# A change to a kernel

A Trainium2 kernel in Tile for eight cores. Each change is traced through the code before it is run; then its result is given, and at the end why.

## The reference

~~~python
import numpy as np
import jax
import jax.numpy as jnp
def _softmax(x, axis=-1):
    return jax.nn.softmax(x, axis=axis)
def _gelu(x):
    return jax.nn.gelu(x, approximate=True)
def _silu(x):
    return jax.nn.silu(x)
def _sigmoid(x):
    return jax.nn.sigmoid(x)
def _layernorm(x, axis=-1, eps=1e-5):
    m = jnp.mean(x, axis=axis, keepdims=True)
    v = jnp.var(x, axis=axis, keepdims=True)
    return (x - m) / jnp.sqrt(v + eps)
def _scatter_add(tgt, idx, src, axis=0):
    return tgt.at[idx].add(src)
def _segment_sum(src, seg, n):
    return jax.ops.segment_sum(src, seg, n)
kernel_name = 'mk_adj_preln_d2_adj_64_eb52b3'
def setup_float32(seed: int = 0):
    np.random.seed(seed)
    _w = jnp.asarray
    def _rec_inputs():
        import jax
        import jax.numpy as jnp
        _gk = jax.random.key(0)
        x = -0.006082 + 1.001 * jax.random.normal(jax.random.fold_in(_gk, 1), (128, 128, 64), jnp.float32)
        _a = jax.random.bernoulli(jax.random.fold_in(_gk, 2), 0.0625, (128, 128, 128))
        _a = jnp.logical_or(_a, jnp.swapaxes(_a, -1, -2))
        _a = jnp.logical_or(_a, jnp.eye(128, dtype=bool))
        _af = _a.astype(jnp.float32)
        _af = _af * jax.random.uniform(jax.random.fold_in(_gk, 3), (128, 128, 128), jnp.float32, 0.05, 4.42607)
        adj = _af
        return x, adj
    x, adj = _rec_inputs()
    def _L0_gnn_setup():
        import jax, jax.numpy as jnp
        import numpy as np
        key = jax.random.key(0)
        ks = jax.random.split(key, 6)
        B, N, F, H, O = (2, 512, 64, 192, 64)
        x = jax.random.normal(ks[0], (B, N, F), dtype=jnp.float32)
        adj = jax.random.normal(ks[1], (B, N, N), dtype=jnp.float32)
        W1 = jax.random.normal(ks[2], (2 * F, H), dtype=jnp.float32) * (1.0 / np.sqrt(2 * F))
        b1 = jax.random.normal(ks[3], (H,), dtype=jnp.float32) * 0.02
        W2 = jax.random.normal(ks[4], (H, O), dtype=jnp.float32) * (1.0 / np.sqrt(H))
        b2 = jax.random.normal(ks[5], (O,), dtype=jnp.float32) * 0.02
        return {'x': x, 'adj': adj, 'W1': W1, 'b1': b1, 'W2': W2, 'b2': b2}
    _L0_gnn_all = _L0_gnn_setup()
    _L0_gnn_in = {k: v for k, v in _L0_gnn_all.items() if k in ('W1', 'b1', 'W2', 'b2', )}
    del _L0_gnn_all
    def _L1_gnn_setup():
        import jax, jax.numpy as jnp
        import numpy as np
        B, N, F_IN, F_OUT = (32, 2048, 64, 64)
        key = jax.random.key(0)
        k1, k2, k3 = jax.random.split(key, 3)
        vertices = jax.random.normal(k1, (B, N, F_IN), dtype=jnp.float32)
        g_mat = jax.random.uniform(k2, (B, N, N), dtype=jnp.float32)
        W = jax.random.normal(k3, (F_OUT, F_IN), dtype=jnp.float32) * (1.0 / np.sqrt(F_IN))
        return {'vertices': vertices, 'g_mat': g_mat, 'W': W}
    _L1_gnn_all = _L1_gnn_setup()
    _L1_gnn_in = {k: v for k, v in _L1_gnn_all.items() if k in ('W', )}
    del _L1_gnn_all
    return {
        "x": x,
        "adj": adj,
        "L0_gnn_W1": _L0_gnn_in["W1"],
        "L0_gnn_b1": _L0_gnn_in["b1"],
        "L0_gnn_W2": _L0_gnn_in["W2"],
        "L0_gnn_b2": _L0_gnn_in["b2"],
        "L1_gnn_W": _L1_gnn_in["W"],
    }
def reference_float32(x, adj, L0_gnn_W1, L0_gnn_b1, L0_gnn_W2, L0_gnn_b2, L1_gnn_W):
    import jax
    import jax.numpy as jnp
    def _L0_gnn_ref(x, adj, W1, b1, W2, b2):
        import jax, jax.numpy as jnp
        import numpy as np
        F = x.shape[-1]
        mask = (adj > 0.0).astype(x.dtype)
        W1a, W1b = (W1[:F], W1[F:])
        xj_proj = x @ W1a
        diff = x[:, :, None, :] - x[:, None, :, :]
        h = jax.nn.relu(xj_proj[:, :, None, :] + diff @ W1b + b1)
        hm = jnp.einsum('bjkh,bjk->bjh', h, mask)
        deg = jnp.sum(mask, axis=-1)
        return hm @ W2 + deg[..., None] * b2
    def _L1_gnn_ref(vertices, g_mat, W):
        import jax, jax.numpy as jnp
        import numpy as np
        B, N, F_IN, F_OUT = (32, 2048, 64, 64)
        agg = jnp.einsum('bnm,bmf->bnf', g_mat, vertices)
        out = jnp.einsum('bnf,of->bno', agg, W)
        return out
    h = jnp.maximum(_layernorm(x, axis=-1), 0.0)
    x = x + _L0_gnn_ref(h, adj, L0_gnn_W1, L0_gnn_b1, L0_gnn_W2, L0_gnn_b2)
    h = jnp.maximum(_layernorm(x, axis=-1), 0.0)
    x = x + _L1_gnn_ref(h, adj, L1_gnn_W)
    return x
_drawn_inputs = setup_float32
def setup_float32(seed=0):
    import zlib
    import numpy as np
    out = dict(_drawn_inputs(seed))
    spreads = {}
    factors = {}
    for name, (base, spread) in spreads.items():
        noise = np.random.default_rng([zlib.crc32(name.encode()), seed]).standard_normal(out[name].shape)
        drawn = base * np.exp(spread * noise) if base else spread * noise
        out[name] = jnp.asarray(drawn.astype(out[name].dtype))
    for name, factor in factors.items():
        out[name] = (out[name] * factor).astype(out[name].dtype)
    return out
def setup_inputs():
    return {k: jnp.asarray(v).astype(jnp.bfloat16) for k, v in setup_float32(0).items()}
def reference(**inputs):
    out = reference_float32(**{k: v.astype(jnp.float32) for k, v in inputs.items()})
    return jax.tree.map(lambda v: v.astype(jnp.bfloat16), out)
~~~

## The kernel

This version passes the check below.

~~~python
from contextlib import ExitStack
import concourse.bass as bass
from concourse import mybir
from concourse.masks import make_identity, make_upper_triangular
BF = mybir.dt.bfloat16
F32 = mybir.dt.float32
ALU = mybir.AluOpType
ACTF = mybir.ActivationFunctionType
NG = 16
F = 64
H = 192
T0 = 34
CHUNK = 8
def input_shard_spec():
    s = ("core_a", "core_b", "hbm")
    return {"x": (s, None, None), "adj": (s, None, None)}
def kernel(tc, ins, outs):
    nc = tc.nc
    x, adj, out = ins["x"], ins["adj"], outs[0]
    w1, b1, w2, b2, wl1 = (ins[k] for k in ("L0_gnn_W1", "L0_gnn_b1", "L0_gnn_W2", "L0_gnn_b2", "L1_gnn_W"))
    with ExitStack() as es:
        cst = es.enter_context(tc.sbuf_pool(name="cst", bufs=1))
        wk = es.enter_context(tc.sbuf_pool(name="wk", bufs=2))
        ev = es.enter_context(tc.sbuf_pool(name="ev", bufs=3))
        pg = es.enter_context(tc.psum_pool(name="pg", bufs=2))
        pa = es.enter_context(tc.psum_pool(name="pa", bufs=2))
        pm = es.enter_context(tc.psum_pool(name="pm", bufs=2))
        X = [cst.tile([128, 4, F], BF, name=f"X{q}") for q in range(4)]
        A = [cst.tile([128, 4, 128], BF, name=f"A{q}") for q in range(4)]
        for q in range(4):
            (nc.scalar if q < 2 else nc.sync).dma_start(out=A[q][:], in_=adj[4 * q : 4 * q + 4].rearrange("g j k -> j g k"))
            nc.sync.dma_start(out=X[q][:], in_=x[4 * q : 4 * q + 4].rearrange("g j f -> j g f"))
        ident = cst.tile([128, 128], BF, name="ident")
        make_identity(nc, ident[:])
        tri = cst.tile([128, 128], BF, name="tri")
        make_upper_triangular(nc, tri[:])
        RC = cst.tile([128, 512], BF, name="RC")
        nc.vector.memset(RC[:], 0.0)
        W1a = cst.tile([128, H], BF, name="W1a")
        W1b = cst.tile([128, H], BF, name="W1b")
        W2t = cst.tile([128, F], BF, name="W2t")
        W2s = cst.tile([64, F], BF, name="W2s")
        W2bd = cst.tile([128, 128], BF, name="W2bd")
        Wn = cst.tile([128, 128], BF, name="Wn")
        b2r = cst.tile([128, 2, F], BF, name="b2r")
        b1c = cst.tile([128, 2], BF, name="b1c")
        nc.vector.memset(W2bd[:], 0.0)
        nc.vector.memset(Wn[:], 0.0)
        for p in (0, 64):
            nc.gpsimd.dma_start(out=W1a[p : p + 64, :], in_=w1[0:64, :])
            nc.gpsimd.dma_start(out=W1b[p : p + 64, :], in_=w1[64:128, :])
            nc.gpsimd.dma_start(out=RC[p : p + 64, 3 * p : 3 * p + H], in_=w1[64:128, :])
            nc.gpsimd.dma_start(out=W2bd[p : p + 64, p : p + 64], in_=w2[128:192, :])
            nc.gpsimd.dma_start(out=Wn[p : p + 64, p : p + 64], in_=wl1[:, :])
            nc.gpsimd.dma_start(out=b1c[p : p + 64, 1:2], in_=b1[128:192].unsqueeze(1))
            nc.gpsimd.dma_start(out=b2r[:, p // 64, :], in_=b2[:].unsqueeze(0).broadcast_to([128, F]))
        nc.gpsimd.dma_start(out=W2t[:], in_=w2[0:128, :])
        nc.gpsimd.dma_start(out=W2s[:], in_=w2[128:192, :])
        nc.gpsimd.dma_start(out=b1c[:, 0:1], in_=b1[0:128].unsqueeze(1))
        b1f = cst.tile([128, 2], F32, name="b1f")
        nc.vector.tensor_copy(b1f[:], b1c[:])
        epsc = cst.tile([128, 1], F32, name="epsc")
        nc.vector.memset(epsc[:], 1e-5)
        o128 = cst.tile([128, 128], BF, name="o128")
        nc.vector.memset(o128[:], 1.0 / 128.0)
        one = cst.tile([128, 1], BF, name="one")
        nc.vector.memset(one[:], 1.0)
        LA = cst.tile([128, 384], BF, name="LA")
        nc.vector.memset(LA[:], 0.0)
        for p in (0, 64):
            nc.vector.tensor_tensor(LA[p : p + 64, 2 * p : 2 * p + 128], W1a[p : p + 64, 0:128], W1b[p : p + 64, 0:128], op=ALU.add)
            nc.vector.tensor_tensor(LA[p : p + 64, 256 + p : 320 + p], W1a[p : p + 64, 128:192], W1b[p : p + 64, 128:192], op=ALU.add)
        pw = pm.tile([128, 256], BF, name="pw", tag="mp")
        nc.tensor.transpose(pw[:, 0:128], W1b[:, 0:128], ident[:])
        nc.tensor.transpose(pw[0:64, 128:256], W1b[:, 128:192], ident[:])
        W1bT = cst.tile([128, 256], BF, name="W1bT")
        nc.vector.tensor_copy(W1bT[:, 0:128], pw[:, 0:128])
        nc.vector.tensor_copy(W1bT[0:64, 128:256], pw[0:64, 128:256])
        pv = pm.tile([128, F], F32, name="pv", tag="mp")
        nc.tensor.matmul(pv[:], lhsT=W1bT[:, 0:128], rhs=W2t[:], start=True, stop=False)
        nc.tensor.matmul(pv[:], lhsT=W1bT[0:64, 128:256], rhs=W2s[:], start=False, stop=True)
        for p in (0, 64):
            nc.vector.tensor_scalar(RC[p : p + 64, 384 + p : 448 + p], pv[p : p + 64, :], -1.0, None, op0=ALU.mult)
        pwt = pm.tile([128, 128], BF, name="pwt", tag="mp")
        nc.tensor.transpose(pwt[:], Wn[:], ident[:])
        WTbd = cst.tile([128, 128], BF, name="WTbd")
        nc.vector.tensor_copy(WTbd[:], pwt[:])
        adjT = [cst.tile([128, 512], BF, name=f"adjT{q}") for q in range(4)]
        mkT = [cst.tile([128, 512], BF, name=f"mkT{q}") for q in range(4)]
        rk = [cst.tile([128, 512], BF, name=f"rk{q}") for q in range(4)]
        ne = [cst.tile([128, 4], F32, name=f"ne{q}") for q in range(4)]
        hn = [cst.tile([128, 4, F], BF, name=f"hn{q}") for q in range(4)]
        G = {}
        def layernorm_stats(xin, n, tag):
            st = wk.tile([128, n, 6], F32, name=f"st{tag}")
            mv = wk.tile([128, n, 2], F32, name=f"mv{tag}")
            for g in range(n):
                nc.vector.bn_stats(out=st[:, g, :], in_=xin[:, g, :])
                nc.vector.bn_aggr(out=mv[:, g, :], in_=st[:, g, :])
            sd = wk.tile([128, n], F32, name=f"sd{tag}")
            nc.scalar.activation(sd[:], mv[:, :, 1], ACTF.Sqrt, bias=epsc[:])
            rs = wk.tile([128, n], F32, name=f"rs{tag}")
            nc.vector.reciprocal(rs[:], sd[:])
            return mv, rs
        def quad_prep(q):
            pt = pm.tile([128, 512], BF, name="pt", tag="mp")
            for g in range(4):
                nc.tensor.transpose(pt[:, g * 128 : (g + 1) * 128], A[q][:, g, :], ident[:])
            nc.scalar.activation(adjT[q][:], pt[:], ACTF.Copy)
            nc.vector.tensor_scalar(mkT[q][:], adjT[q][:], 0.0, None, op0=ALU.is_gt)
            pr = pm.tile([128, 512], F32, name="pr", tag="mp")
            nc.tensor.matmul(pr[:], lhsT=tri[:], rhs=mkT[q][:], start=True, stop=True)
            nc.vector.tensor_tensor(rk[q][:], pr[:], mkT[q][:], op=ALU.mult)
            pd = pm.tile([128, 4], F32, name="pd", tag="mp")
            for g in range(4):
                nc.tensor.matmul(pd[:, g : g + 1], lhsT=mkT[q][:, g * 128 : (g + 1) * 128], rhs=one[:], start=(g == 0), stop=True, skip_group_check=True)
            nc.vector.tensor_scalar(ne[q][:], pd[:], float(T0), float(-T0), op0=ALU.min, op1=ALU.add)
            mv, rs = layernorm_stats(X[q], 4, "a")
            xm = wk.tile([128, 4, F], F32, name="xm")
            nc.gpsimd.tensor_tensor(xm[:], X[q][:], mv[:, :, 0:1].broadcast_to([128, 4, F]), op=ALU.subtract)
            nc.gpsimd.tensor_tensor(hn[q][:], xm[:], rs[:].unsqueeze(2).broadcast_to([128, 4, F]), op=ALU.mult)
        def quad_slots(q):
            G[q] = wk.tile([128, T0, 512], BF, name="G")
            for t in range(T0):
                nc.vector.tensor_scalar(G[q][:, t, :], rk[q][:], float(t + 1), None, op0=ALU.is_equal)
        def pair_prep(p):
            q, o = p // 2, (p % 2) * 2
            ph = pm.tile([128, 128], BF, name="ph", tag="mp")
            nc.tensor.transpose(ph[:], hn[q][:, o : o + 2, :].rearrange("p g f -> p (g f)"), ident[:])
            hT = wk.tile([128, 128], BF, name="hT")
            nc.vector.tensor_scalar(hT[:], ph[:], 0.0, None, op0=ALU.max)
            pc = pm.tile([128, 512], F32, name="pc", tag="mp")
            nc.tensor.matmul(pc[:], lhsT=hT[:], rhs=RC[:], start=True, stop=False, skip_group_check=True)
            nc.tensor.matmul(pc[:, 384:512], lhsT=o128[:], rhs=b2r[:].rearrange("p a f -> p (a f)"), start=False, stop=True, skip_group_check=True)
            C = wk.tile([128, 512], BF, name="C")
            nc.scalar.activation(C[:], pc[:], ACTF.Copy)
            pat = pm.tile([128, 384], F32, name="pat", tag="mp")
            for i in range(3):
                nc.tensor.matmul(pat[:, i * 128 : (i + 1) * 128], lhsT=LA[:, i * 128 : (i + 1) * 128], rhs=hT[:], start=True, stop=True, skip_group_check=True)
            aT = wk.tile([128, 384], BF, name="aT")
            nc.scalar.activation(aT[:, 0:256], pat[:, 0:256], ACTF.Identity, bias=b1f[:, 0:1])
            nc.scalar.activation(aT[:, 256:384], pat[:, 256:384], ACTF.Identity, bias=b1f[:, 1:2])
            ra = wk.tile([128, 384], BF, name="ra")
            nc.vector.tensor_scalar(ra[:], aT[:], 0.0, None, op0=ALU.max)
            return C, aT, ra
        def pair_main(p, C, aT, ra):
            q, o = p // 2, (p % 2) * 2
            acc = pa.tile([128, 512], F32, name="acc")
            mm = nc.tensor.matmul
            kw = dict(skip_group_check=True)
            for g in range(2):
                mm(acc[:, g * F : (g + 1) * F], lhsT=mkT[q][:, (o + g) * 128 : (o + g + 1) * 128], rhs=C[:, 384 + g * F : 448 + g * F], start=(g == 0), stop=False, **kw)
            mm(acc[:, 128:192], lhsT=ra[:, 0:128], rhs=W2t[:], start=False, stop=False, **kw)
            mm(acc[:, 192:256], lhsT=ra[:, 128:256], rhs=W2t[:], start=False, stop=False, **kw)
            mm(acc[:, 128:256], lhsT=ra[:, 256:384], rhs=W2bd[:], start=False, stop=True, **kw)
            for t0 in range(0, T0, CHUNK):
                n = min(CHUNK, T0 - t0)
                for kind in range(3):
                    gp = pg.tile([128, CHUNK, 128], F32, name="gp")
                    for u in range(0, n, 4):
                        m = min(4, n - u)
                        def gsl(g):
                            return G[q][:, t0 + u : t0 + u + m, (o + g) * 128 : (o + g + 1) * 128]
                        if kind < 2:
                            mm(gp[:, u : u + m, :], lhsT=C[:, kind * H : kind * H + 128], rhs=gsl(kind), start=True, stop=True, **kw)
                        else:
                            mm(gp[0:64, u : u + m, :], lhsT=C[:, 128:192], rhs=gsl(0), start=True, stop=True, **kw)
                            mm(gp[64:128, u : u + m, :], lhsT=C[:, 320:384], rhs=gsl(1), start=True, stop=True, **kw)
                    ab = aT[:, kind * 128 : (kind + 1) * 128].unsqueeze(1).broadcast_to([128, n, 128])
                    R = ev.tile([128, CHUNK, 128], BF, name="R")
                    E = ev.tile([128, CHUNK, 128], BF, name="E")
                    nc.scalar.activation(E[:, 0:n, :], gp[:, 0:n, :], ACTF.Copy)
                    nc.vector.tensor_tensor(R[:, 0:n, :], E[:, 0:n, :], ab, op=ALU.max)
                    last = t0 + n >= T0
                    for u in range(n):
                        if kind < 2:
                            mm(acc[:, kind * F : (kind + 1) * F], lhsT=R[:, u, :], rhs=W2t[:], start=False, stop=False, **kw)
                        else:
                            mm(acc[:, 0:128], lhsT=R[:, u, :], rhs=W2bd[:], start=False, stop=(last and u == n - 1), **kw)
            return acc
        def pair_tail(p, acc, E8, cc):
            q, o = p // 2, (p % 2) * 2
            t1 = wk.tile([128, 2, F], F32, name="t1")
            for g in range(2):
                nc.vector.scalar_tensor_tensor(t1[:, g, :], acc[:, 128 + g * F : 192 + g * F], ne[q][:, o + g : o + g + 1], X[q][:, o + g, :], op0=ALU.mult, op1=ALU.add)
            x2 = wk.tile([128, 2, F], F32, name="x2")
            nc.vector.tensor_tensor(x2[:], acc[:, 0:128].rearrange("p (g f) -> p g f", g=2), t1[:], op=ALU.add)
            mv, rs = layernorm_stats(x2, 2, "b")
            xm2 = wk.tile([128, 2, F], F32, name="xm2")
            nc.vector.tensor_tensor(xm2[:], x2[:], mv[:, :, 0:1].broadcast_to([128, 2, F]), op=ALU.subtract)
            h2 = wk.tile([128, 2, F], BF, name="h2")
            nc.vector.scalar_tensor_tensor(h2[:], xm2[:], 0.0, rs[:].unsqueeze(2).broadcast_to([128, 2, F]), op0=ALU.max, op1=ALU.mult)
            pg2 = pm.tile([128, 128], F32, name="pg2", tag="mp")
            for g in range(2):
                nc.tensor.matmul(pg2[g * 64 : g * 64 + 64, :], lhsT=h2[:, g, :], rhs=adjT[q][:, (o + g) * 128 : (o + g + 1) * 128], start=True, stop=True, skip_group_check=True)
            agT = wk.tile([128, 128], BF, name="agT")
            nc.scalar.activation(agT[:], pg2[:], ACTF.Copy)
            po = pm.tile([128, 128], F32, name="po", tag="mp")
            nc.tensor.matmul(po[:], lhsT=agT[:], rhs=WTbd[:], start=True, stop=True)
            y = wk.tile([128, 2, F], BF, name="y")
            nc.vector.tensor_tensor(y[:], po[:].rearrange("p (g f) -> p g f", g=2), x2[:], op=ALU.add)
            cc.remote_dma_broadcast_einops(E8[:], y[:], remote_sem=cc.sems[p], repeat="R p g f -> S p R g f")
        E8 = [cst.tile([128, 8, 2, F], BF, name=f"E8_{p}") for p in range(8)]
        ov = out.rearrange("(r g) j f -> j r g f", r=8)
        with tc.collective(replica_groups=[list(range(8))], shared_outs=[e[:] for e in E8], sems=8) as cc:
            quad_prep(0)
            quad_slots(0)
            pp = pair_prep(0)
            for p in range(8):
                if p % 2 == 0 and p < 6:
                    quad_prep(p // 2 + 1)
                nxt = pair_prep(p + 1) if p < 7 else None
                if p % 2 == 0 and p < 6:
                    quad_slots(p // 2 + 1)
                acc = pair_main(p, *pp)
                pair_tail(p, acc, E8[p], cc)
                pp = nxt
            for p in range(8):
                cc.wait_inc(cc.sems[p], 16, acquire=[E8[p][:]])
                for g in range(2):
                    nc.sync.dma_start(out=ov[:, :, 2 * p + g, :], in_=E8[p][:, :, g, :])
~~~

## The check

Each version is built for the chip and then run in the instruction-level simulator with its race detector on. The run must end, and the outputs must be finite and agree with the reference within bounds. A version can fail by a data race, a semaphore race, a deadlock, NaN or inf, wrong values, a read of memory that it has not written, or a refusal by the build. The simulator fills memory that was never written with NaN and refuses most reads of bytes that still belong to an earlier tile. Tile gives a tile its slot at its first write; tiles of one tag take their slots in the order in which the code first writes them, while other ready work may be reordered; a deadlock over slots is found when the kernel is built.

## Change 1, to the kernel above

~~~diff
--- before.py
+++ after.py
@@ -9,7 +9,8 @@
 NG = 16
 F = 64
 H = 192
-T0 = 34
+T0 = 19
+EB = 128
 CHUNK = 8
 def input_shard_spec():
     s = ("core_a", "core_b", "hbm")
@@ -57,12 +58,16 @@
         nc.gpsimd.dma_start(out=W2t[:], in_=w2[0:128, :])
         nc.gpsimd.dma_start(out=W2s[:], in_=w2[128:192, :])
         nc.gpsimd.dma_start(out=b1c[:, 0:1], in_=b1[0:128].unsqueeze(1))
+        iot = cst.tile([128, EB], F32, name="iot")
+        nc.gpsimd.iota(iot[:], pattern=[[1, EB]], base=0, channel_multiplier=0, allow_small_or_imprecise_dtypes=True)
+        iob = cst.tile([128, EB], F32, name="iob")
+        nc.gpsimd.iota(iob[:], pattern=[[1, EB]], base=T0 + 1, channel_multiplier=0, allow_small_or_imprecise_dtypes=True)
         b1f = cst.tile([128, 2], F32, name="b1f")
         nc.vector.tensor_copy(b1f[:], b1c[:])
         epsc = cst.tile([128, 1], F32, name="epsc")
         nc.vector.memset(epsc[:], 1e-5)
         o128 = cst.tile([128, 128], BF, name="o128")
-        nc.vector.memset(o128[:], 1.0 / 128.0)
+        nc.vector.memset(o128[:], -1.0 / 128.0)
         one = cst.tile([128, 1], BF, name="one")
         nc.vector.memset(one[:], 1.0)
         LA = cst.tile([128, 384], BF, name="LA")
@@ -70,6 +75,11 @@
         for p in (0, 64):
             nc.vector.tensor_tensor(LA[p : p + 64, 2 * p : 2 * p + 128], W1a[p : p + 64, 0:128], W1b[p : p + 64, 0:128], op=ALU.add)
             nc.vector.tensor_tensor(LA[p : p + 64, 256 + p : 320 + p], W1a[p : p + 64, 128:192], W1b[p : p + 64, 128:192], op=ALU.add)
+        RA = cst.tile([128, 384], BF, name="RA")
+        nc.vector.memset(RA[:], 0.0)
+        for p in (0, 64):
+            nc.vector.tensor_scalar(RA[p : p + 64, 3 * p : 3 * p + 128], LA[p : p + 64, 2 * p : 2 * p + 128], -1.0, None, op0=ALU.mult)
+            nc.vector.tensor_scalar(RA[p : p + 64, 3 * p + 128 : 3 * p + H], LA[p : p + 64, 256 + p : 320 + p], -1.0, None, op0=ALU.mult)
         pw = pm.tile([128, 256], BF, name="pw", tag="mp")
         nc.tensor.transpose(pw[:, 0:128], W1b[:, 0:128], ident[:])
         nc.tensor.transpose(pw[0:64, 128:256], W1b[:, 128:192], ident[:])
@@ -80,15 +90,20 @@
         nc.tensor.matmul(pv[:], lhsT=W1bT[:, 0:128], rhs=W2t[:], start=True, stop=False)
         nc.tensor.matmul(pv[:], lhsT=W1bT[0:64, 128:256], rhs=W2s[:], start=False, stop=True)
         for p in (0, 64):
-            nc.vector.tensor_scalar(RC[p : p + 64, 384 + p : 448 + p], pv[p : p + 64, :], -1.0, None, op0=ALU.mult)
+            nc.vector.tensor_scalar(RC[p : p + 64, 384 + p : 448 + p], pv[p : p + 64, :], 1.0, None, op0=ALU.mult)
         pwt = pm.tile([128, 128], BF, name="pwt", tag="mp")
         nc.tensor.transpose(pwt[:], Wn[:], ident[:])
         WTbd = cst.tile([128, 128], BF, name="WTbd")
         nc.vector.tensor_copy(WTbd[:], pwt[:])
         adjT = [cst.tile([128, 512], BF, name=f"adjT{q}") for q in range(4)]
         mkT = [cst.tile([128, 512], BF, name=f"mkT{q}") for q in range(4)]
+        mkN = [cst.tile([128, 512], BF, name=f"mkN{q}") for q in range(4)]
         rk = [cst.tile([128, 512], BF, name=f"rk{q}") for q in range(4)]
         ne = [cst.tile([128, 4], F32, name=f"ne{q}") for q in range(4)]
+        XR = [cst.tile([128, 4, F], F32, name=f"XR{q}") for q in range(4)]
+        rkN = [cst.tile([128, 512], BF, name=f"rkN{q}") for q in range(4)]
+        off = cst.tile([128, NG], F32, name="off")
+        offn = cst.tile([128, NG], F32, name="offn")
         hn = [cst.tile([128, 4, F], BF, name=f"hn{q}") for q in range(4)]
         G = {}
         def layernorm_stats(xin, n, tag):
@@ -108,6 +123,7 @@
                 nc.tensor.transpose(pt[:, g * 128 : (g + 1) * 128], A[q][:, g, :], ident[:])
             nc.scalar.activation(adjT[q][:], pt[:], ACTF.Copy)
             nc.vector.tensor_scalar(mkT[q][:], adjT[q][:], 0.0, None, op0=ALU.is_gt)
+            nc.vector.tensor_scalar(mkN[q][:], adjT[q][:], 0.0, -1.0, op0=ALU.is_gt, op1=ALU.mult)
             pr = pm.tile([128, 512], F32, name="pr", tag="mp")
             nc.tensor.matmul(pr[:], lhsT=tri[:], rhs=mkT[q][:], start=True, stop=True)
             nc.vector.tensor_tensor(rk[q][:], pr[:], mkT[q][:], op=ALU.mult)
@@ -115,10 +131,71 @@
             for g in range(4):
                 nc.tensor.matmul(pd[:, g : g + 1], lhsT=mkT[q][:, g * 128 : (g + 1) * 128], rhs=one[:], start=(g == 0), stop=True, skip_group_check=True)
             nc.vector.tensor_scalar(ne[q][:], pd[:], float(T0), float(-T0), op0=ALU.min, op1=ALU.add)
+            ov = wk.tile([128, 4], BF, name="ov")
+            nc.vector.tensor_scalar(ov[:], pd[:], float(-T0), 0.0, op0=ALU.add, op1=ALU.max)
+            po4 = pm.tile([128, 4], F32, name="po4", tag="mp")
+            nc.tensor.matmul(po4[:], lhsT=tri[:], rhs=ov[:], start=True, stop=True)
+            nc.vector.tensor_copy(offn[:, 4 * q : 4 * q + 4], po4[:])
+            nc.vector.tensor_tensor(off[:, 4 * q : 4 * q + 4], offn[:, 4 * q : 4 * q + 4], ov[:], op=ALU.subtract)
+            nc.gpsimd.tensor_copy(XR[q][:], X[q][:])
             mv, rs = layernorm_stats(X[q], 4, "a")
             xm = wk.tile([128, 4, F], F32, name="xm")
             nc.gpsimd.tensor_tensor(xm[:], X[q][:], mv[:, :, 0:1].broadcast_to([128, 4, F]), op=ALU.subtract)
             nc.gpsimd.tensor_tensor(hn[q][:], xm[:], rs[:].unsqueeze(2).broadcast_to([128, 4, F]), op=ALU.mult)
+        def quad_ranks(q):
+            pk = pm.tile([128, 512], BF, name="pk", tag="mp")
+            for g in range(4):
+                nc.tensor.transpose(pk[:, g * 128 : (g + 1) * 128], rk[q][:, g * 128 : (g + 1) * 128], ident[:])
+            nc.scalar.activation(rkN[q][:], pk[:], ACTF.Copy)
+        def quad_overflow(q, lo, hi):
+            s = slice(4 * q, 4 * q + 4)
+            rko = wk.tile([128, 4, 128], BF, name="rko")
+            nc.vector.tensor_tensor(rko[:], rkN[q][:].rearrange("p (g k) -> p g k", g=4), lo[:, s].unsqueeze(2).broadcast_to([128, 4, 128]), op=ALU.add)
+            jl = wk.tile([128, 4, EB], BF, name="jl")
+            jh = wk.tile([128, 4, EB], BF, name="jh")
+            J = wk.tile([128, 4, EB], BF, name="J")
+            for g in range(4):
+                nc.gpsimd.tensor_scalar(jl[:, g, :], iot[:], lo[:, 4 * q + g : 4 * q + g + 1], None, op0=ALU.is_ge)
+                nc.gpsimd.tensor_scalar(jh[:, g, :], iot[:], hi[:, 4 * q + g : 4 * q + g + 1], None, op0=ALU.is_ge)
+            nc.gpsimd.tensor_tensor(J[:], jl[:], jh[:], op=ALU.subtract)
+            pj = pm.tile([128, 512], BF, name="pj", tag="mp")
+            for g in range(4):
+                nc.tensor.transpose(pj[:, g * 128 : (g + 1) * 128], J[:, g, :], ident[:])
+            JT = wk.tile([128, 4, 128], BF, name="JT")
+            nc.scalar.activation(JT[:].rearrange("p g j -> p (g j)"), pj[:], ACTF.Copy)
+            pq = pm.tile([128, 4, EB], F32, name="pq", tag="mp")
+            for g in range(4):
+                nc.tensor.matmul(pq[:, g, :], lhsT=rko[:, g, :], rhs=J[:, g, :], start=True, stop=True, skip_group_check=True)
+            K = wk.tile([128, 4, EB], BF, name="K")
+            nc.vector.tensor_tensor(K[:], pq[:], iob[:].unsqueeze(1).broadcast_to([128, 4, EB]), op=ALU.is_equal)
+            return J, JT, K
+        def pair_overflow(p, ovf, C, AN, acc, start):
+            J, JT, K = ovf
+            o = (p % 2) * 2
+            mm = nc.tensor.matmul
+            kw = dict(skip_group_check=True)
+            pe = pm.tile([128, 384], F32, name="pe", tag="mp")
+            for g in range(2):
+                c0 = g * H
+                mm(pe[:, g * 128 : (g + 1) * 128], lhsT=C[:, c0 : c0 + 128], rhs=K[:, o + g, :], start=(g == 0), stop=False, **kw)
+                mm(pe[:, g * 128 : (g + 1) * 128], lhsT=AN[:, c0 : c0 + 128], rhs=J[:, o + g, :], start=False, stop=True, **kw)
+            for g in range(2):
+                c0 = g * H + 128
+                mm(pe[g * 64 : g * 64 + 64, 256:384], lhsT=C[:, c0 : c0 + 64], rhs=K[:, o + g, :], start=False, stop=False, **kw)
+                mm(pe[g * 64 : g * 64 + 64, 256:384], lhsT=AN[:, c0 : c0 + 64], rhs=J[:, o + g, :], start=False, stop=True, **kw)
+            RO = wk.tile([128, 384], BF, name="RO")
+            nc.scalar.activation(RO[:, 0:256], pe[:, 0:256], ACTF.Relu, bias=b1f[:, 0:1], scale=-1.0)
+            nc.scalar.activation(RO[:, 256:384], pe[:, 256:384], ACTF.Relu, bias=b1f[:, 1:2], scale=-1.0)
+            py = pm.tile([128, 128], F32, name="py", tag="mp")
+            mm(py[:, 0:64], lhsT=RO[:, 0:128], rhs=W2t[:], start=True, stop=False, **kw)
+            mm(py[:, 64:128], lhsT=RO[:, 128:256], rhs=W2t[:], start=False, stop=False, **kw)
+            for g in range(2):
+                mm(py[:, g * F : (g + 1) * F], lhsT=K[:, o + g, :], rhs=C[:, 384 + g * F : 448 + g * F], start=False, stop=False, **kw)
+            mm(py[:, 0:128], lhsT=RO[:, 256:384], rhs=W2bd[:], start=False, stop=True, **kw)
+            Y = wk.tile([128, 128], BF, name="Y")
+            nc.vector.tensor_tensor(Y[:], py[:], b2r[:].rearrange("p a f -> p (a f)"), op=ALU.add)
+            for g in range(2):
+                mm(acc[:, g * F : (g + 1) * F], lhsT=JT[:, o + g, :], rhs=Y[:, g * F : (g + 1) * F], start=(start and g == 0), stop=start, **kw)
         def quad_slots(q):
             G[q] = wk.tile([128, T0, 512], BF, name="G")
             for t in range(T0):
@@ -142,17 +219,44 @@
             nc.scalar.activation(aT[:, 256:384], pat[:, 256:384], ACTF.Identity, bias=b1f[:, 1:2])
             ra = wk.tile([128, 384], BF, name="ra")
             nc.vector.tensor_scalar(ra[:], aT[:], 0.0, None, op0=ALU.max)
-            return C, aT, ra
-        def pair_main(p, C, aT, ra):
+            pan = pm.tile([128, 384], F32, name="pan", tag="mp")
+            nc.tensor.matmul(pan[:], lhsT=hT[:], rhs=RA[:], start=True, stop=True)
+            AN = wk.tile([128, 384], BF, name="AN")
+            nc.scalar.activation(AN[:], pan[:], ACTF.Copy)
+            return C, aT, ra, AN
+        def fallback():
+            allo = wk.tile([128, 1], F32, name="allo")
+            nc.vector.tensor_reduce(allo[:], offn[:], axis=mybir.AxisListType.X, op=ALU.max)
+            mxi = wk.tile([128, 1], mybir.dt.int32, name="mxi")
+            nc.vector.tensor_copy(mxi[:], allo[:])
+            mx = nc.values_load(mxi[127:128, 0:1], min_val=0, max_val=128 * 128)
+            with tc.If(mx > EB):
+                lo = cst.tile([128, NG], F32, name="lo")
+                hi = cst.tile([128, NG], F32, name="hi")
+                nc.vector.tensor_copy(lo[:], off[:])
+                nc.vector.tensor_copy(hi[:], offn[:])
+                with tc.For_i(EB, mx, EB):
+                    nc.vector.tensor_scalar(lo[:], lo[:], float(-EB), None, op0=ALU.add)
+                    nc.vector.tensor_scalar(hi[:], hi[:], float(-EB), None, op0=ALU.add)
+                    for q in range(4):
+                        ovf = quad_overflow(q, lo, hi)
+                        for p in (2 * q, 2 * q + 1):
+                            C, aT, ra, AN = pair_prep(p)
+                            fa = pa.tile([128, 512], F32, name="acc")
+                            pair_overflow(p, ovf, C, AN, fa, True)
+                            o = (p % 2) * 2
+                            nc.vector.tensor_tensor(XR[q][:, o : o + 2, :], fa[:, 0:128].rearrange("p (g f) -> p g f", g=2), XR[q][:, o : o + 2, :], op=ALU.add)
+        def pair_main(p, ovf, C, aT, ra, AN):
             q, o = p // 2, (p % 2) * 2
             acc = pa.tile([128, 512], F32, name="acc")
             mm = nc.tensor.matmul
             kw = dict(skip_group_check=True)
             for g in range(2):
-                mm(acc[:, g * F : (g + 1) * F], lhsT=mkT[q][:, (o + g) * 128 : (o + g + 1) * 128], rhs=C[:, 384 + g * F : 448 + g * F], start=(g == 0), stop=False, **kw)
+                mm(acc[:, g * F : (g + 1) * F], lhsT=mkN[q][:, (o + g) * 128 : (o + g + 1) * 128], rhs=C[:, 384 + g * F : 448 + g * F], start=(g == 0), stop=False, **kw)
             mm(acc[:, 128:192], lhsT=ra[:, 0:128], rhs=W2t[:], start=False, stop=False, **kw)
             mm(acc[:, 192:256], lhsT=ra[:, 128:256], rhs=W2t[:], start=False, stop=False, **kw)
             mm(acc[:, 128:256], lhsT=ra[:, 256:384], rhs=W2bd[:], start=False, stop=True, **kw)
+            pair_overflow(p, ovf, C, AN, acc, False)
             for t0 in range(0, T0, CHUNK):
                 n = min(CHUNK, T0 - t0)
                 for kind in range(3):
@@ -182,7 +286,7 @@
             q, o = p // 2, (p % 2) * 2
             t1 = wk.tile([128, 2, F], F32, name="t1")
             for g in range(2):
-                nc.vector.scalar_tensor_tensor(t1[:, g, :], acc[:, 128 + g * F : 192 + g * F], ne[q][:, o + g : o + g + 1], X[q][:, o + g, :], op0=ALU.mult, op1=ALU.add)
+                nc.vector.scalar_tensor_tensor(t1[:, g, :], acc[:, 128 + g * F : 192 + g * F], ne[q][:, o + g : o + g + 1], XR[q][:, o + g, :], op0=ALU.mult, op1=ALU.add)
             x2 = wk.tile([128, 2, F], F32, name="x2")
             nc.vector.tensor_tensor(x2[:], acc[:, 0:128].rearrange("p (g f) -> p g f", g=2), t1[:], op=ALU.add)
             mv, rs = layernorm_stats(x2, 2, "b")
@@ -203,17 +307,22 @@
         E8 = [cst.tile([128, 8, 2, F], BF, name=f"E8_{p}") for p in range(8)]
         ov = out.rearrange("(r g) j f -> j r g f", r=8)
         with tc.collective(replica_groups=[list(range(8))], shared_outs=[e[:] for e in E8], sems=8) as cc:
-            quad_prep(0)
+            for q in range(4):
+                quad_prep(q)
+                quad_ranks(q)
+            fallback()
             quad_slots(0)
+            ovf = quad_overflow(0, off, offn)
             pp = pair_prep(0)
             for p in range(8):
-                if p % 2 == 0 and p < 6:
-                    quad_prep(p // 2 + 1)
                 nxt = pair_prep(p + 1) if p < 7 else None
+                acc = pair_main(p, ovf, *pp)
                 if p % 2 == 0 and p < 6:
                     quad_slots(p // 2 + 1)
-                acc = pair_main(p, *pp)
+                    novf = quad_overflow(p // 2 + 1, off, offn)
                 pair_tail(p, acc, E8[p], cc)
+                if p % 2 == 1:
+                    ovf = novf
                 pp = nxt
             for p in range(8):
                 cc.wait_inc(cc.sems[p], 16, acquire=[E8[p][:]])
~~~

### Trace

1. Hunks in order.
 - `T0` 34→19; new `EB = 128`.
 - New `iot`, `iob` (F32 [128,128], GpSimd iota); `o128` becomes -1/128.
 - New `RA` [128,384], negated from `LA`.
 - The sign of `RC[:, 384:512]` becomes +1. New `mkN`, `XR`, `rkN`, `off`, `offn`.
 - `quad_prep` adds `mkN`, `ov`, `po4` (tag mp), `off`/`offn` and the `XR` copy.
 - New `quad_ranks` (`pk`), `quad_overflow` (`pj`, `pq`; J, JT, K) and `pair_overflow` (`pe`, `py`, into `acc`).
 - `pair_prep` adds `pan`/`AN`. New `fallback` with `tc.If` and `tc.For_i`.
 - `pair_main` uses `mkN` and calls `pair_overflow`. The tail reads `XR`.
 - The driver prepares all quads first and moves `quad_slots` after `pair_main`.

2. Signs. The old sum is Σ max(a,c)W2 + mask·(-cW2+b2). Now `C[:,384:]` holds cW2 plus 128·(-1/128)·b2, that is cW2-b2. `mkN` is `is_gt` times -1, so the product is again mask·(-cW2+b2). `mkT` keeps +1 for `pr` and `pd`. The three sign changes agree.

3. Slots. T0=19 gives chunks n=8, 8, 3. In the last, `m = min(4, 3) = 3`, so one matmul of N=384 fills `gp[:, 0:3, :]`, and E, R and the accumulation read only `0:n`. `ne` = min(deg,19)-19 removes the empty slots' relu(a). A degree above 19 gives ne=0 and leaves ranks 20 and up to the overflow path.

4. Offsets. `po4` = triᵀ·ov. The same `tri` makes the inclusive rank, so `offn` is the inclusive prefix over j and `off` the exclusive one. `ov` is at most 109, exact in bf16; PSUM is fp32. `ov` inside `quad_prep` is a local name, so the outer output view `ov` is not overwritten.

5. Edge list. J[j,e] = (e≥off)-(e≥offn), one exactly for off≤e<offn. `rko[j,k]` = rank+off, and `pq[k,e]` = rank(j(e),k)+off. It equals T0+1+e only for rank = 20+(e-off). Could rank ≤19 or a zero rank match? That needs off ≥ e+1, where J is zero. Could bf16 rounding hurt? Targets stop at 20+127=147, below 256, and larger values cannot round down to them. An unused e has pq=0 against at least 20, so K=0. Exact.

6. Overflow values. `RA` for p=64 writes 192:320 from `LA[64:128, 128:256]` and 320:384 from `LA[64:128, 320:384]`, matching the `c0 = g*H` layout of C and AN. `pe` = c-a without b1; Relu with scale -1 and bias b1 gives relu(a-c). `py` adds cW2-b2 through K, and `Y` adds b2: relu(a-c)W2+cW2 = max(a,c)W2, just what step 2 still lacks for these edges. Unused e give a finite Y, but their JT rows are zero.

7. Written bits. In `pe`, only `start=(g == 0)` on `pe[:, 0:128]` clears. The Trainium skill's PSUM page says this clears the whole bank over the quadrants written, here all four. Columns 128:256 and both halves of 256:384 therefore overwrite on first touch and then add. For 256:384 the halves lie in different quadrants, so one half's bits do not affect the other. `py[:, 0:64]` clears, 64:128 overwrites, the rest adds. `acc[:, 0:128]` was set by the `mkN` matmuls before `pair_overflow(..., False)`, so JT adds. In the fallback `fa` clears at g=0 and g=1 overwrites. Every byte read from pe, py and fa has been written.

8. PSUM space. `gp` is 4096 B, two banks, times 2 = 4; acc 2; mp 2: eight. `pq` is 2048 B, `pan` and `pe` 1536 B: one bank each.

9. SBUF. G falls from 34816 to 19456 B per slot, saving 30720 B over two. Added cst is about 15 KiB (mkN, rkN, XR, RA, iotas), and added wk about 8.5 KiB per slot. The total shrinks or grows by little, near 140 KiB.

10. Slot order. Does `pair_prep(p+1)` before `pair_main(p)` need a third C, aT, ra or AN? It reuses p-1's, whose last readers stand in `pair_main(p-1)`. J/JT/K: `quad_overflow(1)` at p=0 takes slot 2; `quad_overflow(2)` at p=2 needs quad 0's slot, last read in `pair_main(1)`. G follows likewise. At p=1 `ovf = novf` hands quad 1 to p=2; at p=7 novf is merely stale and unread. mp: pe is consumed into RO before Y needs py, pj into JT, pq into K; no third mp tile is held. `acc(p)` is released in `pair_tail(p)`, with two slots. No cycle appears.

11. Operand rules. GpSimd touches only SBUF (`iot`, `lo`, `jl`, `jh`, X, XR). Transposes `pk`, `pj` are bf16 to bf16. VectorE `K`, `Y` and the XR update each take one PSUM input. SBUF pairs start in the same quadrant, including `RA`'s 64-partition pieces. `allo` reduces along the free axis.

12. Fallback. `mxi[127:128]` is partition 127, holding each graph's total; the maximum decides. Expected degree is about 16.4 with spread about 3.7, so overflow is near 70 per graph and most cores skip the branch. If taken, each trip shifts lo/hi by -128, redoes the edge block and adds to XR; trips at 128, 256, ... below mx cover e≥128. lo/hi are written inside the branch before the loop reads them. All off, offn, rkN and hn writes, and the XR copy, come from the four `quad_prep`/`quad_ranks` calls earlier. The internals of `values_load` and a loop with a register end are not printed; the lines are consistent in use.

13. Tail and output. XR is a float copy of X, updated only in the branch; `pair_tail` reads it afterwards through dependencies Tile tracks. The wait on `cc.sems[p]` and the E8 sends are untouched.

14. Weighing. No fault survives. The riskiest new access is the accumulation of `JT`·`Y` into the open `acc` bank; `start=(start and g == 0)` with start False closes it. Residual doubt lies in building the runtime branch and loop inside the collective. A pass is forecast.

Verdict before the run: it passes the check (chance of passing: 79 in 100).

### Result

The version passed the check.

## Why change 1 passed

A near version gave wrong values:

~~~text
AssertionError: relative error 3.882142e-02 > 2e-2
assert 0.038821423165304826 < 0.02
~~~

From that version to this one:

~~~diff
--- before.py
+++ after.py
@@ -68,5 +68,5 @@
         nc.vector.memset(epsc[:], 1e-5)
         o128 = cst.tile([128, 128], BF, name="o128")
-        nc.vector.memset(o128[:], 1.0 / 128.0)
+        nc.vector.memset(o128[:], -1.0 / 128.0)
         one = cst.tile([128, 1], BF, name="one")
         nc.vector.memset(one[:], 1.0)
@@ -91,5 +91,5 @@
         nc.tensor.matmul(pv[:], lhsT=W1bT[0:64, 128:256], rhs=W2s[:], start=False, stop=True)
         for p in (0, 64):
-            nc.vector.tensor_scalar(RC[p : p + 64, 384 + p : 448 + p], pv[p : p + 64, :], -1.0, None, op0=ALU.mult)
+            nc.vector.tensor_scalar(RC[p : p + 64, 384 + p : 448 + p], pv[p : p + 64, :], 1.0, None, op0=ALU.mult)
         pwt = pm.tile([128, 128], BF, name="pwt", tag="mp")
         nc.tensor.transpose(pwt[:], Wn[:], ident[:])
@@ -98,4 +98,5 @@
         adjT = [cst.tile([128, 512], BF, name=f"adjT{q}") for q in range(4)]
         mkT = [cst.tile([128, 512], BF, name=f"mkT{q}") for q in range(4)]
+        mkN = [cst.tile([128, 512], BF, name=f"mkN{q}") for q in range(4)]
         rk = [cst.tile([128, 512], BF, name=f"rk{q}") for q in range(4)]
         ne = [cst.tile([128, 4], F32, name=f"ne{q}") for q in range(4)]
@@ -123,4 +124,5 @@
             nc.scalar.activation(adjT[q][:], pt[:], ACTF.Copy)
             nc.vector.tensor_scalar(mkT[q][:], adjT[q][:], 0.0, None, op0=ALU.is_gt)
+            nc.vector.tensor_scalar(mkN[q][:], adjT[q][:], 0.0, -1.0, op0=ALU.is_gt, op1=ALU.mult)
             pr = pm.tile([128, 512], F32, name="pr", tag="mp")
             nc.tensor.matmul(pr[:], lhsT=tri[:], rhs=mkT[q][:], start=True, stop=True)
@@ -188,7 +190,9 @@
             mm(py[:, 0:64], lhsT=RO[:, 0:128], rhs=W2t[:], start=True, stop=False, **kw)
             mm(py[:, 64:128], lhsT=RO[:, 128:256], rhs=W2t[:], start=False, stop=False, **kw)
+            for g in range(2):
+                mm(py[:, g * F : (g + 1) * F], lhsT=K[:, o + g, :], rhs=C[:, 384 + g * F : 448 + g * F], start=False, stop=False, **kw)
             mm(py[:, 0:128], lhsT=RO[:, 256:384], rhs=W2bd[:], start=False, stop=True, **kw)
             Y = wk.tile([128, 128], BF, name="Y")
-            nc.vector.tensor_copy(Y[:], py[:])
+            nc.vector.tensor_tensor(Y[:], py[:], b2r[:].rearrange("p a f -> p (a f)"), op=ALU.add)
             for g in range(2):
                 mm(acc[:, g * F : (g + 1) * F], lhsT=JT[:, o + g, :], rhs=Y[:, g * F : (g + 1) * F], start=(start and g == 0), stop=start, **kw)
@@ -249,5 +253,5 @@
             kw = dict(skip_group_check=True)
             for g in range(2):
-                mm(acc[:, g * F : (g + 1) * F], lhsT=mkT[q][:, (o + g) * 128 : (o + g + 1) * 128], rhs=C[:, 384 + g * F : 448 + g * F], start=(g == 0), stop=False, **kw)
+                mm(acc[:, g * F : (g + 1) * F], lhsT=mkN[q][:, (o + g) * 128 : (o + g + 1) * 128], rhs=C[:, 384 + g * F : 448 + g * F], start=(g == 0), stop=False, **kw)
             mm(acc[:, 128:192], lhsT=ra[:, 0:128], rhs=W2t[:], start=False, stop=False, **kw)
             mm(acc[:, 192:256], lhsT=ra[:, 128:256], rhs=W2t[:], start=False, stop=False, **kw)
~~~

The easiest place to break is the sum owed by an edge of rank above 19. The reference needs relu(a-c)W2 + b2. The main path splits relu(a-c) into max(a,c) - c. The matmul with `mkN` (formerly `mkT`) puts -cW2 + b2 into `acc` for every neighbour, overflow edges included, because the mask is only `is_gt` on `adjT`. Only ranks 1 to 19 have a slot that supplies max(a,c)W2. An overflow edge must therefore bring relu(a-c)W2 + cW2.

The line that keeps this right is `lhsT=K[:, o + g, :], rhs=C[:, 384 + g * F : 448 + g * F]` into `py`. With the flipped signs in `o128` and `RC` it adds cW2 - b2. `op=ALU.add` with `b2r` then restores b2, and `mkN` keeps the main term's sign.

The near version wrote `nc.vector.tensor_copy(Y[:], py[:])`, where `py` held only relu(a-c)W2. Each overflow edge thus kept a surplus -cW2. That gives finite, wrong output, which fits `relative error 3.882142e-02 > 2e-2`. The message names no element, so the link rests on the algebra of the differing lines. The rule comes from the code.

On a chip. No chip run of this version is shown, and a pass in the simulator leaves that open.

The trace in hindsight. The forecast was right. Step 6 decided it: relu(a-c)W2+cW2 is what step 2's masked sum leaves owing.

Step 9 is false in its sums. "about 15 KiB" of cst is 14336 B: `mkN`, `rkN` and `XR` 4096 each, the iotas 1024, `RA` 768, `off`, `offn`, `lo` and `hi` 256. "about 8.5 KiB" of wk per slot is 7952 B before padding. Against 30720 B saved, its conclusion stands.

Step 3's "one matmul of N=384" holds for kinds 0 and 1 only. For kind 2 two matmuls fill `gp[0:64, ...]` and `gp[64:128, ...]`, so its conclusion also stands.

Step 14 picks `JT`·`Y` into `acc` as riskiest; the near version has that line unchanged and failed without the `K`·`C` term.

The pass settles the build doubt over the branch and loop. Step 12 left `values_load` and the loop's register end unread; whether the branch body ran is not shown.

To carry over. When some terms of a sum move to a second path that uses another algebraic form, check which correction the first path still applies to those terms, and that the second path cancels it once, with the right sign and bias.
